# A change to a kernel

A Trainium2 kernel in raw Bass. Each change is traced through the code before it is run; then its result is given, and at the end why.

## The inputs

From the reference program:

~~~python
kernel_name = 'mk_decoder_postln_d1_seqx_r4_51a430'
~~~

The reference program's inputs, by name, type and shape:

~~~text
x: float32 [4, 1024, 256]
ctx_1024: float32 [4, 154, 256]
L0_attn_W_in: float32 [1024, 256]
L0_attn_conv_w: float32 [512, 1, 4]
L0_attn_conv_b: float32 [512]
L0_attn_W_x: float32 [33, 512]
L0_attn_A_log: float32 [512, 16]
L0_attn_D_param: float32 [512]
L0_attn_W_dt: float32 [512, 1]
L0_attn_b_dt: float32 [512]
L0_attn_W_out: float32 [256, 512]
L0_xattn_Wq: float32 [256, 16, 16]
L0_xattn_Wk: float32 [256, 16, 16]
L0_xattn_Wv: float32 [256, 16, 16]
L0_xattn_bq: float32 [16, 16]
L0_xattn_bk: float32 [16, 16]
L0_xattn_bv: float32 [16, 16]
L0_xattn_Wo: float32 [16, 16, 256]
L0_xattn_bo: float32 [256]
L0_ffn_gate_W: float32 [256, 4]
L0_ffn_gate_b: float32 [4]
L0_ffn_W1: float32 [4, 256, 256]
L0_ffn_b1: float32 [4, 256]
L0_ffn_g1: float32 [4, 256]
L0_ffn_be1: float32 [4, 256]
L0_ffn_W2: float32 [4, 256, 256]
L0_ffn_b2: float32 [4, 256]
L0_ffn_g2: float32 [4, 256]
L0_ffn_be2: float32 [4, 256]
~~~

## The kernel

This version passes the check below. Parts that the changes do not touch are left out, as marked.

~~~python
import concourse.bass as bass
from concourse import mybir
from contextlib import ExitStack
import math
import numpy as np
F32 = mybir.dt.float32
BF16 = mybir.dt.bfloat16
ALU = mybir.AluOpType
ACT = mybir.ActivationFunctionType
AX = mybir.AxisListType
P = 128
BATCH, L, DM = 4, 1024, 256
DI, NS, TAPS = 512, 16, 4
CT = DI // P
KT = DM // P
HALF = 512
# ... lines 17 to 19 left out
CPB = L // TC
NCH = BATCH * CPB
CTT = TC // P
# ... lines 23 to 29 left out
NL = L // HALF
NH, HD, S = 16, 16, 154
BLK = 32
HG = P // BLK
G = NH // HG
# ... lines 35 to 38 left out
def mamba_block(nc, x, xT, w_in, w_x, w_out, par, ident_sb, ident, sel_bc, sel_p, c_dram, x1, ahead, s_ahead, ps, early, late, shared,
                w, ctxT):
    with ExitStack() as ctx:
# ... lines 42 to 50 left out
        stage, x1T, kT, kTr, v_sb, v_rem, ctx_sb, qT, neg = (late[n] for n in ("stage", "x1T", "kT", "kTr", "v", "v_rem",
                                                                             "ctx", "qT", "neg"))
# ... lines 53 to 86 left out
        w_ps = ps[:, 7, :]
# ... lines 88 to 115 left out
        s_step = sem("s_step")
        s_abs = sem("s_abs")
        s_sp = sem("s_sp")
        s_dt = sem("s_dt")
        s_u = sem("s_u")
        s_b = sem("s_b")
        s_decay = sem("s_decay")
        s_bu = sem("s_bu")
        s_scan = sem("s_scan")
        s_carry = sem("s_carry")
        s_arg = sem("s_arg")
        s_dA = sem("s_dA")
        s_inj = sem("s_inj")
        s_zero = sem("s_zero")
        s_sc = sem("s_sc")
        s_sum = sem("s_sum")
        s_y = sem("s_y")
        s_yb = sem("s_yb")
        s_yc = sem("s_yc")
        s_out = sem("s_out")
        s_r = sem("s_r")
        s_st = sem("s_st")
        s_mv = sem("s_mv")
        s_nw = sem("s_nw")
        s_ln = sem("s_ln")
        s_norm = sem("s_norm")
# ... lines 142 to 147 stand in the diff
            return r * per + more if b is None else b * (CPB * per) + (r * per + more)
        def shift(i, n):
            return (i[0], i[1] + n)
        def is_first(i):
            return i[0] is None and i[1] == 0
        def loads(i):
            b, r = i
            n = 16 * (r // 2 + 1)
            return n if b is None else b * (16 * CPB // 2) + n
        def tokens(i, more=0, count=TC):
            return bass.ds(at(i, TC, more), count)
        def turns(eng, turn):
            for r in range(NCH):
                turn((None, r), prepare=r + 1 < NCH, finish=r >= 1, settle=r >= 2)
        block = ctx.enter_context(nc.Block())
        @block.sync
        def _(sp):
            def load_xT(k):
                q = k[1] % 2
                sp.dma_start(xT_sb[:, q, :, :], xT[:, tokens(k)].rearrange("(k p) n -> p k n", p=P))\
                  .then_inc(s_xT[q], 16)
            def load_res(k):
                q = k[1] % 2
                sp.dma_start(res[:, q, :, :], x[tokens(k), :].rearrange("(t p) n -> p t n", p=P)).then_inc(s_res[q], 16)
            def load_c(k):
                q = k[1] % 2
# ... lines 174 to 182 left out
            def turn(i, prepare, finish, settle):
                k = shift(i, 1)
                if i[0] is not None or i[1] + 2 < NCH:
# ... lines 186 to 193 left out
                if i[1] == NCH - 2:
                    sp.wait_ge(s_in, 4 * NCH)
                    sp.dma_start(stage[:, :, :], x1[bass.ds(0, L), :].rearrange("(t p) n -> p t n", p=P)).then_inc(s_stage, 16)
                    sp.wait_ge(s_proj, NCH)
# ... lines 198 to 219 left out
            store_x1((None, NCH - 2))
            store_x1((None, NCH - 1))
            sp.wait_ge(s_x1[0], 16 * NCH // 2)
            sp.wait_ge(s_x1[1], 16 * NCH // 2)
        @block.tensor
        def _(pe):
            def in_proj(k, pair):
                q = k[1] % 2
                if pair == 0:
                    pe.wait_ge(s_xT[q], loads(k))
                    if not is_first(k):
                        pe.wait_ge(s_abs, at(k, 2 * CT, 0))
                        pe.wait_ge(s_r, at(k, CTT, 0))
                else:
                    pe.wait_ge(s_xic, at(k, 2, 1))
                for e in range(2):
                    j = 2 * pair + e
                    for c in range(KT):
                        last = nc.tensor.matmul(w_ps[:, e * TC:(e + 1) * TC], w_ssm[:, c, j * P:(j + 1) * P],
                                                xT_sb[:, q, c, :], start=c == 0, stop=c == KT - 1)
                last.then_inc(s_xi, 1)
            def conv(k, pair):
# ... lines 242 to 248 left out
                for e in range(2):
                    j = 2 * pair + e
                    for back in range(TAPS):
                        skip = back if first else 0
                        last = nc.tensor.matmul(w_ps[:, e * TC + skip:(e + 1) * TC], diag_w[:, TAPS - 1 - back, j, :],
                                                xi[:, j, HALO + skip - back:HALO + TC - back],
                                                start=back == 0, stop=back == TAPS - 1, skip_group_check=True)
                last.then_inc(s_in, 1)
            def z_tile(k, t):
                if t == 0:
                    pe.wait_ge(s_xc, at(k, CT, CT))
                else:
                    pe.wait_ge(s_zc, at(k, CTT, t))
                for c in range(KT):
                    last = nc.tensor.matmul(w_ps[:, :], xT_sb[:, k[1] % 2, c, t * P:(t + 1) * P],
                                            w_gate[:, c, :], start=c == 0, stop=c == KT - 1)
                last.then_inc(s_in, 1)
            def project(k):
                pe.wait_ge(s_silu, at(k, 1, 1))
                pe.wait_ge(s_zc, at(k, CTT, CTT))
                for j in range(CT):
                    last = nc.tensor.matmul(w_ps[0:PROJ, 0:TC], w_x_sb[:, j, :], xs[:, k[1] % 2, j, :],
                                            start=j == 0, stop=j == CT - 1)
                last.then_inc(s_proj, 1)
            def step_row(k):
                pe.wait_ge(s_projc, at(k, 2, 2))
                nc.tensor.matmul(w_ps[:, 0:TC], sel_p_sb[:, :], proj[:, k[1] % 2, :], start=True, stop=True)\
                  .then_inc(s_step, 1)
            def y_back(k, t):
                if t == 0:
                    more = k[0] is not None or k[1] + 2 < NCH
                    pe.wait_ge(s_y, at(k, 16, 48))
# ... lines 281 to 287 stand in the diff
                    last = nc.tensor.transpose(w_ps[:, j * P:(j + 1) * P], yg[:, t, j * P:(j + 1) * P], ident_sb[:, :])
                last.then_inc(s_yb, 1)
            def out_tile(k, t):
                if t == 0:
                    pe.wait_ge(s_yc, at(k, CTT, CTT))
                else:
                    pe.wait_ge(s_r, at(k, CTT, 2 * CTT + t))
                for j in range(CT):
                    nc.tensor.matmul(w_ps[:, 0:DM], y_sb[:, t, j * P:(j + 1) * P], w_out_sb[:, j, :],
                                     start=j == 0, stop=False)
                if t == 0:
                    pe.wait_ge(s_res[k[1] % 2], loads(k))
                nc.tensor.matmul(w_ps[:, 0:DM], ident_sb[:, :], res[:, k[1] % 2, t, :], start=False, stop=True)\
                  .then_inc(s_out, 1)
            def b_row(i, n):
                if n == 0:
                    pe.wait_ge(s_split, at(i, 2, 2))
                pe.wait_ge(s_bu, at(i, 4 * NS, 4 * n + 4))
                nc.tensor.matmul(b_ps[n % 2][:, 0:TC], sel_bc_sb[:, n, :], parts[:, i[1] % 2, :], start=True, stop=True)\
                  .then_inc(s_b, 1)
            def add_state(i, n):
                if n == 0:
                    pe.wait_ge(s_y, at(i, 16, 32))
                if n == SKIP_AT:
                    for t in range(CTT):
                        for j in range(CT):
# ... lines 314 to 324 left out
            def context(u):
                half, c = u // KT, u % KT
                if u == 0:
                    pe.wait_ge(s_ahead, len(ahead) * 16)
                    pe.wait_ge(s_stage, 16)
                    pe.wait_ge(s_r, CTT * NCH)
                else:
                    pe.wait_ge(s_xtc, u)
                for t in range(TT // 2):
                    last = nc.tensor.matmul(w_ps[:, t * P:(t + 1) * P], stage[:, half * (TT // 2) + t, c * P:(c + 1) * P],
                                            ident_sb[:, :], start=t == 0, stop=True, is_transpose=True, skip_group_check=True)
                last.then_inc(s_xt, 1)
            def keys(h):
                if h == 0:
                    pe.wait_ge(s_xtc, NL * KT)
                    pe.wait_ge(s_ctx, 16)
                else:
                    pe.wait_ge(s_kp, 2)
                for e in range(2):
                    g = 2 * h + e
                    for c in range(KT):
                        last = nc.tensor.matmul(w_ps[:, e * TC:e * TC + S], w["wk"][:, c, g * P:(g + 1) * P], ctx_sb[:, c, :],
                                                start=c == 0, stop=c == KT - 1)
                last.then_inc(s_kv, 1)
            def query(v):
                half, g = v // G, v % G
                if v == 0:
                    pe.wait_ge(s_kp, G)
                else:
# ... lines 354 to 363 stand in the diff
                pe.wait_ge(s_y, ALL_Y)
                for c in range(KT):
                    nc.tensor.matmul(ps[:, 5, :], ctx_sb[:, c, 0:SM], w["wv"][:, c, :], start=c == 0, stop=c == KT - 1)
                for j in range(HG):
                    for c in range(KT):
                        last = nc.tensor.matmul(
                            ps[BLK * j:BLK * j + SR, 6, 0:P].rearrange("p (g c) -> p g c", c=BLK), ctx_sb[:, c, SM:S],
                            w["wv"][:, c, :].rearrange("p (g j c) -> p g j c", j=HG, c=BLK)[:, :, j, :],
# ... lines 372 to 390 stand in the diff
                        rows = slice(BLK * j, BLK * (j + 1))
                        last = nc.tensor.matmul(ps[:, base + j, m * S:(m + 1) * S], qT[rows, pair + m, t * P:(t + 1) * P],
                                                kT[rows, pair + m, :], start=True, stop=True)
                last.then_inc(s_s1, 1)
            def round_neg(half):
                pe.wait_ge(s_max, TOP * (half + 1))
                for g in range(G):
                    for t in range(TG):
                        last = nc.tensor.transpose(ps[:, g, t * P:(t + 1) * P], neg[:, t * G + g, :], ident_sb[:, :])
                last.then_inc(s_mt, 1)
            def turn(i, prepare, finish, settle):
                k, last = shift(i, 1), shift(i, -1)
                work = []
                if i[1] == NCH - 1:
                    work += [(u, lambda u=u: context(u)) for u in range(NL * KT)]
                    work += [(4, lambda: keys(0)), (5, lambda: keys(1))]
                    work += [(6 + v, lambda v=v: query(v)) for v in range(G)]
                    work += [(14, lambda: query(G)), (15, lambda: query(G + 1))]
                if prepare:
                    work += [(0, lambda: in_proj(k, 0)), (1, lambda: in_proj(k, 1)), (2, lambda: conv(k, 0)),
                             (4, lambda: conv(k, 1)), (5, lambda: z_tile(k, 0)), (6, lambda: z_tile(k, 1)),
                             (8, lambda: project(k)), (9, lambda: step_row(k))]
                if finish:
                    early_by = 0 if prepare else 1
                    work += [(11 - early_by, lambda: y_back(last, 0)), (12 - early_by, lambda: y_back(last, 1)),
                             (13 - early_by, lambda: out_tile(last, 0)), (14 - early_by, lambda: out_tile(last, 1))]
                for n in range(NS):
                    if n + 2 < NS:
                        b_row(i, n + 2)
                    elif prepare:
                        b_row(k, n + 2 - NS)
                    if n >= LAG:
                        add_state(i, n - LAG)
                    elif finish:
                        add_state(last, NS + n - LAG)
                    for place, what in work:
                        if place == n:
                            what()
            pe.sem_inc(s_r, 2 * CTT)
            pe.wait_ge(s_in_w, 16)
            first = (None, 0)
            for pair in range(2):
                in_proj(first, pair)
            pe.wait_ge(s_wc, TAPS * CT)
            for pair in range(2):
                conv(first, pair)
            pe.wait_ge(s_gate_w, 16)
            for t in range(CTT):
                z_tile(first, t)
            pe.wait_ge(s_const, 4 * 16)
            project(first)
            step_row(first)
            b_row(first, 0)
            b_row(first, 1)
            pe.wait_ge(s_par, 2 + CT)
            turns(pe, turn)
# ... lines 447 to 467 stand in the diff
            round_neg(1)
        @block.scalar
        def _(act):
            def take_xi(k, pair):
                if pair == 0 and k[1]:
                    act.wait_ge(s_in, at(k, 4, -2))
                    if k[1] % CPB:
                        nc.scalar.activation(xi[:, :, 0:HALO], xi[:, :, TC:TC + HALO], ACT.Copy).then_inc(s_halo, 1)
                        act.wait_ge(s_halo, k[1] - k[1] // CPB)
                act.wait_ge(s_xi, at(k, 2, pair + 1))
                nc.scalar.activation(xi[:, 2 * pair:2 * pair + 2, HALO:HALO + TC],
                                     w_ps[:, :].rearrange("p (j n) -> p j n", j=2), ACT.Copy).then_inc(s_xic, 1)
            def take_conv(k, h):
                act.wait_ge(s_in, at(k, 4, h + 1))
                if h == 0 and (k[0] is not None or k[1] >= 2):
                    act.wait_ge(s_sum, at(k, NS, RING + 2 - 2 * NS))
                for e in range(2):
                    j = 2 * h + e
                    nc.scalar.activation(xs[:, k[1] % 2, j, :], w_ps[:, e * TC:(e + 1) * TC], ACT.Identity,
                                         bias=col("conv_b", j)).then_inc(s_xc, 1)
            def take_z(k, t):
                act.wait_ge(s_in, at(k, 4, 2 + t + 1))
                nc.scalar.activation(zc[:, t, :], w_ps[:, :], ACT.Copy).then_inc(s_zc, 1)
            def silus(k):
                q = k[1] % 2
                nc.scalar.preload_act_table_set("silu_and_others")
# ... lines 494 to 499 left out
            def copies(k):
                act.wait_ge(s_proj, at(k, 1, 1))
                nc.scalar.activation(proj[:, k[1] % 2, :], w_ps[0:PROJ, 0:TC], ACT.Copy).then_inc(s_projc, 1)
                nc.scalar.activation(lead[:, :], w_ps[0:PARTS * BC, 0:TC], ACT.Identity,
# ... lines 504 to 507 left out
            def next_lead(k):
                act.wait_ge(s_split, at(k, 2, 1))
                nc.scalar.activation(lead[:, :], rest[:, :], ACT.Identity,
                                     scale=par_sb[0:PARTS * BC, MASKS + 1:MASKS + 2]).then_inc(s_lead, 1)
            def terms(k, j):
                if j == 0:
                    act.wait_ge(s_step, at(k, 1, 1))
                nc.scalar.activation(dt_sb[:, k[1] % 2, j, :], w_ps[:, 0:TC], ACT.Abs,
                                     scale=col("W_dt", j), bias=col("b_dt", j)).then_inc(s_abs, 1)
                nc.scalar.activation(relu[:, j, :], w_ps[:, 0:TC], ACT.Relu,
# ... lines 518 to 524 left out
            def take_y_back(k, t):
                act.wait_ge(s_yb, at(k, CTT, t + 1))
                nc.scalar.activation(y_sb[:, t, :], w_ps[:, :], ACT.Copy).then_inc(s_yc, 1)
            def take_sum(k, t):
                act.wait_ge(s_out, at(k, CTT, t + 1))
                nc.scalar.activation(res[:, k[1] % 2, t, :], w_ps[:, 0:DM], ACT.Copy).then_inc(s_r, 1)
            def normalise(k):
                act.wait_ge(s_nw, at(k, 7, 7))
                for t in range(CTT):
                    tile = res[:, k[1] % 2, t, :]
                    nc.scalar.activation(tile, tile, ACT.Identity, scale=rstd[:, t:t + 1],
# ... lines 536 to 548 left out
                            nc.scalar.activation(carry[:, (n - RING) % NS, :], state[:, n % RING, :, TC - 1],
                                                 ACT.Copy).then_inc(s_carry, 1)
                    nc.scalar.activation(decay[:, n % RING, j, 1:], dt_sb[:, i[1] % 2, j, 1:], ACT.Exp,
                                         scale=negA[:, j * NS + n:j * NS + n + 1]).then_inc(s_decay, 1)
            def take_context(u):
                half, c = u // KT, u % KT
                if u == 0:
                    act.wait_ge(s_ahead, len(ahead) * 16)
                    nc.scalar.mul(w["bqk"][:, 0:G], w["bqk"][:, 0:G], HD ** -0.5).then_inc(s_prep, 1)
                act.wait_ge(s_xt, u + 1)
                nc.scalar.activation(x1T[:, c, half * HALF:(half + 1) * HALF], w_ps[:, :], ACT.Copy).then_inc(s_xtc, 1)
            def take_keys(h):
                act.wait_ge(s_kv, h + 1)
                for e in range(2):
                    g = 2 * h + e
                    nc.scalar.activation(kT[:, g, :], w_ps[:, e * TC:e * TC + S], ACT.Identity,
                                         bias=w["bqk"][:, G + g:G + g + 1]).then_inc(s_kp, 1)
            def spare_keys():
                act.wait_ge(s_kp, G)
                act.wait_ge(s_prep, 4)
                for j in range(HG):
                    rows = slice(BLK * j, BLK * (j + 1))
                    nc.scalar.activation(kTr[rows, :, BLK * j:BLK * j + SR], kT[rows, :, SM:S], ACT.Copy).then_inc(s_kvc, 1)
            def take_query(v):
                half, g = v // G, v % G
                act.wait_ge(s_q, v + 1)
                if v == 0:
                    act.wait_ge(s_prep, 4)
                    act.wait_ge(s_sc, RING + (NCH - 1) * NS)
                nc.scalar.activation(qT[:, g, half * HALF:(half + 1) * HALF], w_ps[:, :], ACT.Identity,
                                     scale=HD ** -0.5, bias=w["bqk"][:, g:g + 1]).then_inc(s_qc, 1)
            def turn(i, prepare, finish, settle):
                k, last, old = shift(i, 1), shift(i, -1), shift(i, -2)
                work = []
                if i[1] == NCH - 1:
                    work += [(4 + u, lambda u=u: take_context(u)) for u in range(NL * KT)]
                    work += [(8, lambda: take_keys(0)), (9, lambda: take_keys(1)), (9, lambda: spare_keys())]
                    work += [(10 + v, lambda v=v: take_query(v)) for v in range(G)]
                if settle:
                    work += [(0, lambda: take_sum(old, 0)), (1, lambda: take_sum(old, 1)), (5, lambda: guess(old)),
                             (9, lambda: normalise(old))]
                if prepare:
                    work += [(3, lambda: take_xi(k, 0)), (4, lambda: take_xi(k, 1)), (5, lambda: take_conv(k, 0)), (7, lambda: take_conv(k, 1)), (8, lambda: take_z(k, 0)),
                             (9, lambda: take_z(k, 1)), (10, lambda: silus(k)), (11, lambda: copies(k)),
                             (12, lambda: terms(k, 0)), (12, lambda: terms(k, 1)), (12, lambda: terms(k, 2)),
                             (12, lambda: terms(k, 3)), (12, lambda: softplus(k)),
                             (13, lambda: next_lead(k))]
                if finish:
                    work += [(14, lambda: take_y_back(last, 0)), (15, lambda: take_y_back(last, 1))]
                if prepare:
                    work.append((15, lambda: first_decay(k)))
                for n in range(NS):
                    step(i, n)
                    for place, what in work:
                        if place == n:
                            what()
            act.sem_inc(s_scan, RING * 2)
            act.wait_ge(s_zero, 1)
            act.sem_inc(s_y, 32)
            act.wait_ge(s_par_in, 16)
            nc.scalar.activation(negA[:, :], par_sb[:, 0:CT * NS], ACT.Exp).then_inc(s_par, 1)
            first, last = (None, 0), (None, NCH - 1)
            for pair in range(2):
                take_xi(first, pair)
            for pair in range(2):
                take_conv(first, pair)
            for t in range(CTT):
                take_z(first, t)
            silus(first)
            copies(first)
            for j in range(CT):
                terms(first, j)
            softplus(first)
            next_lead(first)
            first_decay(first)
            act.wait_ge(s_par, 2)
# ... lines 625 to 640 stand in the diff
        def _(pool):
            def make_dt(k):
                q = k[1] % 2
                pool.wait_ge(s_sp, at(k, 2, 2))
                nc.gpsimd.tensor_tensor(dt_sb[:, q, :, :], dt_sb[:, q, :, :], relu[:, :, :], ALU.add).then_inc(s_dt, 1)
            def make_u(k):
                q = k[1] % 2
                pool.wait_ge(s_dt, at(k, 1, 1))
                nc.gpsimd.tensor_tensor(u_sb[:, q, :, :], dt_sb[:, q, :, :], xs[:, q, :, :], ALU.mult).then_inc(s_u, 1)
            def first_arg(k):
                q = k[1] % 2
                if is_first(k):
                    pool.wait_ge(s_par, 2)
                pool.wait_ge(s_dt, at(k, 1, 1))
                nc.gpsimd.tensor_tensor(first_dA[:, q, :, :], dt_sb[:, q, :, 0].unsqueeze(1).to_broadcast([P, NS, CT]),
                                        negA[:, :].rearrange("p (j n) -> p n j", n=NS), ALU.mult).then_inc(s_arg, 1)
            def injections(k, first, last):
                if k[1] % CPB == 0:
                    pool.sem_inc(s_inj, 1)
                    return
                if first == 0:
                    pool.wait_ge(s_dA, at(k, 1, 1))
                pool.wait_ge(s_carry, at(k, NS, last - NS))
                nc.gpsimd.tensor_tensor(inject[:, first:last, :], first_dA[:, k[1] % 2, first:last, :],
                                        carry[:, first:last, :], ALU.mult).then_inc(s_inj, 1)
            def split(k, step):
# ... lines 667 to 674 left out
            def variance(k):
# ... lines 676 to 681 left out
                nc.gpsimd.tensor_tensor(newt[:, :], newt[:, :], half, ALU.mult).then_inc(s_mv, 1)
# ... lines 683 to 689 left out
            def newton(k):
# ... lines 691 to 695 left out
                nc.gpsimd.tensor_tensor(newt[:, :], newt[:, :], half, ALU.mult).then_inc(s_nw, 1)
# ... lines 697 to 704 left out
            def turn(i, prepare, finish, settle):
# ... lines 706 to 714 left out
                if i[1] == NCH - 1:
# ... lines 716 to 730 left out
            half, one_half, per_dm, eps, minus_half = (coef[:, c, :] for c in range(5))
# ... lines 732 to 734 left out
            first, last = (None, 0), (None, NCH - 1)
# ... lines 736 to 746 left out
        def _(dve):
# ... lines 748 to 755 left out
            def moments(k, t):
                q = k[1] % 2
                dve.wait_ge(s_r, at(k, CTT, 2 * CTT + t + 1))
# ... lines 759 to 770 left out
            def add_carry(i, n, h):
# ... lines 772 to 776 left out
                elif m == 2 * (NS - RING):
# ... lines 778 to 791 left out
            def step(i, n, prepare, between):
                make_bu(i, n, 1)
                between(4 * n)
                scans(i, n, 0)
                add_carry(i, n, 1)
                between(4 * n + 1)
                if n + 1 < NS:
                    make_bu(i, n + 1, 0)
                elif prepare:
                    make_bu(shift(i, 1), 0, 0)
                between(4 * n + 2)
                scans(i, n, 1)
                if n + 1 < NS:
                    add_carry(i, n + 1, 0)
                elif prepare:
                    add_carry(shift(i, 1), 0, 0)
                between(4 * n + 3)
            def turn(i, prepare, finish, settle):
                last, old = shift(i, -1), shift(i, -2)
                work = []
                if finish:
                    work += [(4 * 2 + 1, lambda: take_y(last))]
                if settle:
                    work += [(4 * 0 + 3, lambda: moments(old, 0)), (4 * 1 + 3, lambda: moments(old, 1))]
                def between(place):
                    for p, what in work:
                        if p == place:
                            what()
# ... lines 820 to 826 stand in the diff
                nc.vector.tensor_reduce(neg[:, u:u + 2, :].rearrange("p m (j c) -> p j m c", c=BLK)[:, :, :, HD],
                                        ps[:, base:base + HG, 0:2 * S].rearrange("p j (m n) -> p j m n", n=S),
                                        AX.X, ALU.max).then_inc(s_max, 1)
            def round_neg(half):
                q = qT[:, :, half * HALF:(half + 1) * HALF]
                dve.wait_ge(s_mt, half + 1)
                nc.vector.tensor_tensor(q, q, ps[:, 0:G, :], ALU.subtract).then_inc(s_qm, 1)
            def values():
                dve.wait_ge(s_kv, 3)
                nc.vector.tensor_tensor(v_sb[:, :, :].rearrange("p h c -> p (h c)"), ps[:, 5, :], w["bv"][:, :],
                                        ALU.add).then_inc(s_kvc, 2)
                for j in range(HG):
                    rows = slice(BLK * j, BLK * j + SR)
                    nc.vector.tensor_tensor(
                        v_rem[rows, :, BLK * j:BLK * (j + 1)], ps[rows, 6, 0:P].rearrange("p (g c) -> p g c", c=BLK),
                        w["bv"][rows, :].rearrange("p (g j c) -> p g j c", j=HG, c=BLK)[:, :, j, :],
                        ALU.add).then_inc(s_kvc, 1)
            dve.sem_inc(s_bu, 8)
            dve.sem_inc(s_sc, RING)
            dve.wait_ge(s_par_in, 16)
            dve.wait_ge(s_ident, 16)
            for j in range(CT):
                for tap in range(TAPS - 1, -1, -1):
                    nc.vector.tensor_scalar(diag_w[:, tap, j, :], ident_sb[:, :], col("conv_w", j, tap), None,
                                            ALU.mult).then_inc(s_wc, 1)
            dve.wait_ge(s_par, 1)
            nc.vector.tensor_scalar(negA[:, :], negA[:, :], -1.0, None, ALU.mult).then_inc(s_par, 1)
            dve.wait_ge(s_const, 4 * 16)
            for j in range(CT):
                nc.vector.tensor_scalar(diag_D[:, j, :], ident_sb[:, :], col("D", j), None, ALU.mult).then_inc(s_par, 1)
            first, last = (None, 0), (None, NCH - 1)
            make_bu(first, 0, 0)
            turns(dve, turn)
            for t in range(CTT):
                moments(shift(last, -1), t)
# ... lines 862 to 867 stand in the diff
            round_max(5)
            moments(last, 1)
# ... lines 870 to 876 stand in the diff
def attn_ffn_block(nc, x1, ctxT, ident_sb, w, ps, late, shared, g2, be2, bias_rows, before, out):
    U = G * NL
    NT = TT // TG
    with ExitStack() as ctx:
        def sb(name, shape, dt=F32):
            return ctx.enter_context(nc.sbuf_tensor(name, shape, dt))
        def sem(name):
            return ctx.enter_context(nc.semaphore(name))
        wq_sb, wk_sb, wv_sb, wo_sb, w1_sb, w2_sb = (w[n] for n in ("wq", "wk", "wv", "wo", "w1", "w2"))
        bqk_sb, bv_sb, swap_sb, gw_sb, gb_sb = (w[n] for n in ("bqk", "bv", "swap", "gw", "gb"))
        lnp_sb = w["lnp"]
        g2_sb = sb("g2_sb", [P, E * DM])
        be2_sb = sb("be2_sb", [P, E * DM])
        before_sb = sb("before_sb", [P, E * E])
        biases = sb("biases", [P, 2, E * DM])
        xa = sb("xa", [P, TT, DM])
        stage, x1T, kT, kTr, v_sb, v_rem, ctx_sb, qT, neg, oT, xt = (late[n] for n in ("stage", "x1T", "kT", "kTr", "v", "v_rem",
                                                                                     "ctx", "qT", "neg", "oT", "xt"))
        xT = x1T
        big = sb("big", [P, 2, TG, E * DM])
        pT_rem = sb("pT_rem", [P, 2, HALF])
        hT = sb("hT", [P, E * KT, HALF])
        pT = hT
        raw = sb("raw", [P, 2, HALF])
        lnd = sb("lnd", [P, 2, HALF])
        stats = sb("stats2", [P, TG * E, 6])
# ... lines 903 to 917 left out
        s_stage, s_ctx, s_xt, s_xtc, s_kv, s_kvc, s_q, s_qc, s_s1, s_max, s_mt, s_qm = (
# ... lines 919 to 932 left out
        s_r = sem("a_r")
# ... lines 934 to 957 left out
        TRB = KT * NL
# ... lines 959 to 975 left out
        def _(sp):
# ... lines 977 to 988 left out
            def turn(b, more, tail):
                if more:
# ... lines 991 to 994 left out
                    sp.wait_ge(s_r, b * TT + TT)
# ... lines 996 to 1002 left out
        def _(pe):
            def transposes(src, bank, done):
                for u in range(NL * KT):
                    half, k = u // KT, u % KT
                    for i in range(TG):
                        last = nc.tensor.matmul(ps[:, bank + u, i * P:(i + 1) * P],
                                                src[:, half * TG + i, k * P:(k + 1) * P], ident_sb[:, :],
# ... lines 1010 to 1034 left out
            def query(b, half, g):
                v = half * G + g
                if v == 0:
                    pe.wait_ge(s_xtc, b * TRB + TRB)
                elif v >= G:
                    pe.wait_ge(s_qc, b * U + v - G + 1)
                for k in range(KT):
                    last = nc.tensor.matmul(ps[:, 4 + g, :], wq_sb[:, k, g * P:(g + 1) * P],
                                            x1T[:, k, half * HALF:(half + 1) * HALF], start=k == 0, stop=k == KT - 1)
                last.then_inc(s_q, 1)
            def round_max(b, r, base, free):
                if r == 0:
                    pe.wait_ge(s_kvc, b * KVB + KVB)
                if r > free:
                    pe.wait_ge(s_max, b * RB + r - free)
                if r == HB:
                    pe.wait_ge(s_qm, b * NL + 1)
                t, pair = r // 2, 2 * (r % 2)
                if r % HB < 2:
                    pe.wait_ge(s_qc, b * U + (r // HB) * G + pair + 2)
                for m in range(2):
                    for j in range(HG):
                        rows = slice(BLK * j, BLK * (j + 1))
                        last = nc.tensor.matmul(ps[:, base + j, m * S:(m + 1) * S], qT[rows, pair + m, t * P:(t + 1) * P],
                                                kT[rows, pair + m, :], start=True, stop=True)
                last.then_inc(s_s1, 1)
            def round_neg(b, half, base):
                pe.wait_ge(s_max, b * RB + HB * (half + 1))
                for g in range(G):
                    for i in range(TG):
                        last = nc.tensor.transpose(ps[:, base + g, i * P:(i + 1) * P], neg[:, i * G + g, :], ident_sb[:, :])
                last.then_inc(s_mt, 1)
            def one_round(b, what, base=4, free=0):
                kind, r = what
                if kind == "max":
                    round_max(b, r, base, free)
                else:
                    round_neg(b, r, base)
            def turn(b, more, tail):
                def scores(u):
                    g, half = u // NL, u % NL
                    tokens = slice(half * HALF, (half + 1) * HALF)
                    if u == 0:
                        pe.wait_ge(s_qm, b * NL + NL)
# ... lines 1079 to 1082 left out
                    for j in range(HG):
                        rows = slice(BLK * j, BLK * (j + 1))
                        last = nc.tensor.matmul(ps[:, j, :], kT[rows, g, 0:SM], qT[rows, g, tokens], start=True, stop=True)
# ... lines 1086 to 1088 left out
                    nc.tensor.matmul(ps[:, 4, :], kTr[:, g, :], qT[:, g, tokens], start=True, stop=True).then_inc(s_s2, 1)
                def values(u):
                    g = u // NL
                    pe.wait_ge(s_exp, b * 3 * U + 3 * u + 3)
                    if u >= 2:
                        pe.wait_ge(s_raw, b * U + u - 1)
                    nc.tensor.matmul(ps[:, 5 + u % 2, :], v_rem[:, g, :], pT_rem[:, u % 2, :],
                                     start=True, stop=False, skip_group_check=True)
                    for j in range(HG):
                        last = nc.tensor.matmul(ps[BLK * j:BLK * (j + 1), 5 + u % 2, :], v_sb[:, HG * g + j, :],
                                                pT[:, HG * (u % 2) + j, :], start=False, stop=True,
                                                skip_group_check=True)
                    last.then_inc(s_pv, 1)
# ... lines 1102 to 1112 left out
                for u in range(U + 2):
                    if u < U:
                        scores(u)
                    if 1 <= u <= U:
                        values(u - 1)
# ... lines 1118 to 1128 left out
                for t in range(TG, TT):
                    pe.wait_ge(s_r, b * TT + t - 3)
                    project(t, range(G))
                work = rounds() if more else []
                if more:
                    context(b + 1)
                    pe.wait_ge(s_r, b * TT + TT)
                    keys_values(b + 1, 0)
                    for g in range(G):
                        query(b + 1, 0, g)
                    for g in range(G):
                        query(b + 1, 1, g)
                        one_round(b + 1, work.pop(0), base=0)
                    pe.wait_ge(s_max, (b + 1) * RB + EARLY)
                def gate():
                    for t in range(TT):
                        for k in range(KT):
                            last = nc.tensor.matmul(ps[:, 7, HALF - TT * E + t * E:HALF - TT * E + (t + 1) * E],
# ... lines 1147 to 1152 left out
                if more:
                    pe.wait_ge(s_qc, (b + 1) * U + U)
                gate()
                for t in range(TT):
                    pe.wait_ge(s_pre, b * 2 * TT + t + 1)
                    for h in range(2):
                        dst = ps[:, 2 * (t % 2) + h, :]
                        for k in range(KT):
                            last = nc.tensor.matmul(dst, xT[:, k, t * P:(t + 1) * P], w1_sb[:, k, h * HALF:(h + 1) * HALF],
# ... lines 1162 to 1170 left out
                if more:
                    pe.wait_ge(s_qm, (b + 1) * NL + NL)
# ... lines 1173 to 1201 left out
        def _(act):
            def copy_transposed(b, dst, bank, ready, done):
                for u in range(NL * KT):
                    half, k = u // KT, u % KT
                    act.wait_ge(ready, b * TRB + u + 1)
                    nc.scalar.activation(dst[:, k, half * HALF:(half + 1) * HALF], ps[:, bank + u, :],
                                         ACT.Copy).then_inc(done, 1)
            def query(b, u):
                half, g = u // G, u % G
                act.wait_ge(s_q, b * U + u + 1)
                nc.scalar.activation(qT[:, g, half * HALF:(half + 1) * HALF], ps[:, 4 + g, :], ACT.Identity,
                                     scale=HD ** -0.5, bias=bqk_sb[:, g:g + 1]).then_inc(s_qc, 1)
# ... lines 1214 to 1219 left out
            def weigh_tile(b, n, i, pairs):
                if i == 0 and 0 in pairs:
                    act.wait_ge(s_shift, b * NT + (n + 1))
                for e in pairs:
                    c = i * E + e
                    tile = big[:, n, i, e * DM:(e + 1) * DM]
                    last = nc.scalar.activation(tile, tile, ACT.Identity, scale=scale2[:, c:c + 1], bias=shift2[:, c:c + 1])
                if E - 1 in pairs:
                    last.then_inc(s_n2, 1)
            def turn(b, more, tail):
# ... lines 1230 to 1238 left out
                def preset(t):
                    if t < 2:
                        act.wait_ge(s_ytc, b * TRB + TRB)
                    elif t < TT + 2:
# ... lines 1243 to 1265 left out
                if more:
                    copy_transposed(b + 1, x1T, 4, s_xt, s_xtc)
                    guess(b, 0, cols0)
                    for u in range(U):
                        query(b + 1, u)
# ... lines 1271 to 1331 left out
        def _(dve):
# ... lines 1333 to 1359 left out
            def keys_values(b, bank):
                dve.wait_ge(s_kv, b * 3 + 3)
                keys = ps[:, bank:bank + 2, :].rearrange("p a (g n) -> p (a g) n", n=256)
                nc.vector.tensor_tensor(kT[:, :, :], keys[:, :, 0:S], bqk_sb[:, G:2 * G].unsqueeze(2).to_broadcast([P, G, S]),
                                        ALU.add).then_inc(s_kvc, 1)
                dve.wait_ge(s_kvc, b * KVB + 1)
                for j in range(HG):
                    rows = slice(BLK * j, BLK * (j + 1))
                    nc.vector.tensor_copy(kTr[rows, :, BLK * j:BLK * j + SR], kT[rows, :, SM:S]).then_inc(s_kvc, 1)
                nc.vector.tensor_tensor(v_sb[:, :, :].rearrange("p h c -> p (h c)"), ps[:, bank + 2, :], bv_sb[:, :],
                                        ALU.add).then_inc(s_kvc, 1)
                for j in range(HG):
                    rows = slice(BLK * j, BLK * j + SR)
                    nc.vector.tensor_tensor(
                        v_rem[rows, :, BLK * j:BLK * (j + 1)], ps[rows, bank + 3, 0:P].rearrange("p (g c) -> p g c", c=BLK),
                        bv_sb[rows, :].rearrange("p (g j c) -> p g j c", j=HG, c=BLK)[:, :, j, :],
                        ALU.add).then_inc(s_kvc, 1)
            def round_max(b, r, base):
                u = (r % HB) * 2
                dve.wait_ge(s_s1, b * RB + r + 1)
                nc.vector.tensor_reduce(neg[:, u:u + 2, :].rearrange("p m (j c) -> p j m c", c=BLK)[:, :, :, HD],
                                        ps[:, base:base + HG, 0:2 * S].rearrange("p j (m n) -> p j m n", n=S),
                                        AX.X, ALU.max).then_inc(s_max, 1)
            def round_neg(b, half, base):
                q = qT[:, :, half * HALF:(half + 1) * HALF]
                dve.wait_ge(s_mt, b * NL + half + 1)
                nc.vector.tensor_tensor(q, q, ps[:, base:base + G, :], ALU.subtract).then_inc(s_qm, 1)
            def one_round(b, what, base=4):
                kind, r = what
                if kind == "max":
                    round_max(b, r, base)
                else:
                    round_neg(b, r, base)
# ... lines 1393 to 1420 left out
            def gate_scores(b):
                dve.wait_ge(s_gate, b + 1)
                nc.vector.tensor_tensor(sc[:, :, :], ps[:, 7, HALF - TT * E:HALF].rearrange("p (t e) -> p t e", e=E),
# ... lines 1424 to 1459 left out
            def turn(b, more, tail):
# ... lines 1461 to 1465 left out
                def divide(u):
                    g, half = u // NL, u % NL
                    dve.wait_ge(s_lnd, b * 2 * U + 2 * u + 2)
                    nc.vector.tensor_tensor(oT[:, g, half * HALF:(half + 1) * HALF], raw[:, u % 2, :], lnd[:, u % 2, :],
# ... lines 1470 to 1485 left out
                for t in range(TT):
                    dve.wait_ge(s_proj, b * TT + t + 1)
                    nc.vector.tensor_tensor(xt[:, t, :], xa[:, t, :], ps[:, t % 4, 0:DM], ALU.add).then_inc(s_r, 1)
                    dve.wait_ge(s_r, b * TT + t + 1)
# ... lines 1490 to 1502 left out
                for r in range(EARLY if more else 0):
                    one_round(b + 1, work.pop(0), base=0)
# ... lines 1505 to 1581 left out
def decoder_block(nc, x, xT, w_in, w_x, w_out, par, ident, sel_bc, sel_p, ctxT, wq, wk, wv, wo, bqk, bv, swap,
                  w1, w2, gw, gb, lnp, bias_rows, g2, be2, before, out):
    c_dram = nc.dram_tensor("c_scratch", (NCH * NS, TC), F32).ap()
    x1 = nc.dram_tensor("x1_scratch", (BATCH * L, DM), F32).ap()
    channels = lambda a: a.rearrange("(k p) n -> p k n", p=P)
    with ExitStack() as ctx:
# ... lines 1588 to 1591 left out
        ps = ctx.enter_context(nc.psum_tensor("ps", [P, 8, HALF], F32))
# ... lines 1593 to 1612 left out
        late["qT"], late["oT"] = views(c_area, (G, L), (G, L))
# ... lines 1614 to 1617 left out
        for name, shape, source in (
                ("wq", [P, KT, G * P], channels(wq)), ("bqk", [P, 2 * G], bqk), ("wk", [P, KT, G * P], channels(wk)),
# ... lines 1620 to 1642 left out
    before = np.tri(E, k=-1, dtype=np.float32).reshape(E * E)
    return dict(ident=np.eye(P, dtype=np.float32), sel_bc=sel_bc, sel_p=sel_p, swap=swap, before=before)
def _layout(inputs):
# ... lines 1646 to 1667 left out
    return dict(
# ... lines 1669 to 1671 left out
        wq=heads(xatt("Wq")), wk=heads(xatt("Wk")), wv=heads(xatt("Wv")), wo=wo.reshape(NH * BLK, DM),
# ... lines 1673 to 1678 left out
_ARGS = ["x", "xT", "w_in", "w_x", "w_out", "par", "ident", "sel_bc", "sel_p", "ctxT", "wq", "wk", "wv", "wo",
# ... lines 1680 to 1694 left out
~~~

## The check

Each version is built for the chip and then run in the instruction-level simulator with its race detector on. The run must end, and the outputs must be finite and agree with the reference within bounds. A version can fail by a data race, a semaphore race, a deadlock, NaN or inf, wrong values, a read of memory that it has not written, or a refusal by the build. The simulator fills memory that was never written with NaN and refuses most reads of bytes that still belong to an earlier tile. The race detector takes semaphore waits and drains, with what follows from them, as order. Queue order serves between TensorE's matmuls and transposes, except in the row-tile case below; on another engine it does not order a compute instruction's write after an earlier compute instruction's read, whatever the distance. It also counts as data races, when nothing orders them, two engines on one PSUM bank and 32-partition quadrant, reads included; two matmuls from different row tiles of one tiling mode into one bank and quadrant; and two Pool instructions in which different Q7 cores both read or both write the same 16 partitions, the cores being counted from each operand's start partition. A wait on an engine's compute instruction covers its earlier compute instructions. Most reads of SBUF or PSUM bytes last written under another tensor's name are refused, padding included.

## Change 1, to the kernel above

~~~diff
--- before.py
+++ after.py
@@ -142,6 +142,8 @@
         s_prep, s_stage, s_ctx, s_xt, s_xtc, s_kv, s_kp, s_kvc, s_q, s_qc, s_s1, s_max, s_mt, s_qm = (
             shared[n] for n in ("prep", "stage", "ctx", "xt", "xtc", "kv", "kp", "kvc", "q", "qc", "s1", "max", "mt", "qm"))
         TOP = TT // 2 * G // 2
+        def max_bank(r):
+            return 0 if r < TOP - 1 or r > TOP and r % 2 else 4
         ALL_SCANS, ALL_Y, ALL_SUMS = (RING + NCH * NS) * 2, 32 + 16 * NCH, 2 * CTT + CTT * NCH
         def at(i, per, more=0):
             b, r = i
@@ -281,7 +283,7 @@
                     pe.wait_ge(s_abs, at(k, 2 * CT, 6 * CT) if more else 2 * CT * NCH)
                     if not more:
                         pe.wait_ge(s_r, at(k, CTT, 2 * CTT))
-                        pe.wait_ge(s_qc, G + 2 * (k[1] - NCH + 2))
+                        pe.wait_ge(s_qc, G + 3 * (k[1] - NCH + 2))
                 else:
                     pe.wait_ge(s_yc, at(k, CTT, t))
                 for j in range(CT):
@@ -354,10 +356,8 @@
                     pe.wait_ge(s_qc, v)
                 if v == G:
                     pe.wait_ge(s_r, ALL_SUMS - CTT)
-                elif v == G + 2:
-                    pe.wait_ge(s_r, ALL_SUMS)
                 for c in range(KT):
-                    last = nc.tensor.matmul(w_ps[:, :], w["wq"][:, c, g * P:(g + 1) * P],
+                    last = nc.tensor.matmul(ps[:, 7 if v < G + 2 else 4, :], w["wq"][:, c, g * P:(g + 1) * P],
                                             x1T[:, c, half * HALF:(half + 1) * HALF], start=c == 0, stop=c == KT - 1)
                 last.then_inc(s_q, 1)
             def values():
@@ -372,19 +372,22 @@
                             start=c == 0, stop=c == KT - 1)
                 last.then_inc(s_kv, 1)
             def round_max(r):
-                base = 0 if r < TOP else 4 * (r % 2)
                 if r == 0:
                     pe.wait_ge(s_scan, ALL_SCANS)
                     pe.wait_ge(s_qc, G)
-                elif r < TOP:
+                elif r < TOP - 1:
                     pe.wait_ge(s_max, r)
+                elif r == TOP - 1:
+                    pe.wait_ge(s_r, ALL_SUMS)
+                    pe.wait_ge(s_qc, NL * G)
+                    pe.wait_ge(s_kvc, 10)
                 elif r == TOP:
+                    pe.wait_ge(s_max, r)
+                elif r == TOP + 1:
                     pe.wait_ge(s_qm, 1)
-                    pe.wait_ge(s_qc, NL * G)
-                elif r == TOP + 1:
-                    pe.wait_ge(s_kvc, 10)
                 else:
                     pe.wait_ge(s_max, r - 1)
+                base = max_bank(r)
                 t, pair = r // 2, 2 * (r % 2)
                 for m in range(2):
                     for j in range(HG):
@@ -447,21 +450,21 @@
             last = (None, NCH - 1)
             add_state(last, NS - 2)
             round_max(0)
+            query(G + 2)
             add_state(last, NS - 1)
             round_max(1)
             y_back(last, 0)
+            values()
             round_max(2)
             y_back(last, 1)
             round_max(3)
             out_tile(last, 0)
+            query(G + 3)
             round_max(4)
             out_tile(last, 1)
             round_max(5)
-            query(G + 2)
             round_max(6)
-            query(G + 3)
             round_max(7)
-            values()
             round_neg(0)
             for r in range(TOP, 2 * TOP):
                 round_max(r)
@@ -625,16 +628,15 @@
             turns(act, turn)
             for t in range(CTT):
                 take_sum(shift(last, -1), t)
-            take_query(G)
-            take_query(G + 1)
+            for v in range(G, G + 3):
+                take_query(v)
             guess(shift(last, -1))
             take_y_back(last, 0)
             take_y_back(last, 1)
             normalise(shift(last, -1))
-            for t in range(CTT):
-                take_sum(last, t)
-            take_query(G + 2)
+            take_sum(last, 0)
             take_query(G + 3)
+            take_sum(last, 1)
             guess(last)
             normalise(last)
         @block.gpsimd
@@ -820,7 +822,7 @@
                 for n in range(NS):
                     step(i, n, prepare, between)
             def round_max(r):
-                base, u = 0 if r < TOP else 4 * (r % 2), (r % TOP) * 2
+                base, u = max_bank(r), (r % TOP) * 2
                 if r == 0:
                     dve.wait_ge(s_prep, 4)
                 dve.wait_ge(s_s1, r + 1)
@@ -862,6 +864,7 @@
             round_max(0)
             round_max(1)
             take_y(last)
+            values()
             for r in range(2, 5):
                 round_max(r)
             moments(last, 0)
@@ -870,7 +873,6 @@
             round_max(6)
             round_max(7)
             round_neg(0)
-            values()
             for r in range(TOP, 2 * TOP):
                 round_max(r)
             round_neg(1)
~~~

### Trace

1. Hunks in order.
   - Helper `max_bank(r)`: base 0 or 4 for the score rounds.
   - `y_back`: the last chunk's `s_qc` threshold goes from G+2 to G+3.
   - `query`: the `s_r >= ALL_SUMS` wait goes. The output becomes `ps[:, 7 if v < G + 2 else 4, :]`.
   - TensorE `round_max`: waits regrouped, base from `max_bank`.
   - TensorE tail: `query(G+2)`, `query(G+3)` and `values()` move earlier.
   - ScalarE tail: `take_query(G..G+2)` together, `take_query(G+3)` between the two `take_sum(last, ·)`.
   - VectorE `round_max`: base from `max_bank`.
   - VectorE tail: `values()` moves to just after `take_y(last)`.

2. Constants. `w_ps[:, :]` splits as j=2 by TC, so TC=256, CTT=2, CPB=4, NCH=16. TT=8, G=4, so TOP=8. `ALL_Y = 32+256 = 288` and `ALL_SUMS = 4+32 = 36`. `w_ps = ps[:, 7, :]` is bank 7.

3. `max_bank` by hand. r=0..6 gives 0, r=7 gives 4, r=8 gives 4, r=9 gives 0, r=10 gives 4, r=11 gives 0, r=15 gives 0. Both engines call the same function, so writer and reader agree on the base.

4. Are the round banks free when rewritten?
   - r=1..6 wait `s_max >= r`, so banks 0-3 have been reduced.
   - r=7 writes banks 4-7. It waits `s_r >= 36` (bank 7 sums copied), `s_qc >= 8` (all queries copied) and `s_kvc >= 10`. The last counts 4 from `spare_keys`, 2 from the main value add and 4 from the remainders: 10.
   - `round_neg(0)` waits `s_max >= 8` and takes banks 0-3.
   - r=8 waits `s_max >= 8`, which clears banks 4-7.
   - r=9 reuses banks 0-3 after `s_qm >= 1`, the VectorE subtract that read them.
   - r=10 waits `s_max >= 9`, which is r=8's reduction; r=11 waits 10, and so on.
   No conflict lies in the rounds.

5. Could r=8 reuse `neg` too early? VectorE runs `round_neg(0)`, waiting `s_mt >= 1`, before its `round_max(8)`. That semaphore follows the TensorE transposes which read `neg`, so the write is ordered.

6. Bank 4 for `query(6)`. TensorE reaches it after `round_max(0)`, which waited `s_scan >= ALL_SCANS`. `add_state(last, 15)` is still to come. Whether its accumulators touch bank 4 depends on left-out lines. `values` guards banks 5 and 6 with `s_y >= ALL_Y`, which fits accumulators there, but nothing printed settles bank 4.

7. Is there a deadlock in the new tail?
   - `query(6)` waits `s_qc >= 6`, met by `take_query(5)`, which follows `take_sum(14, ·)` on ScalarE.
   - `y_back(last, 0)` waits `s_y >= 288`, met by VectorE's `take_y(last)` after rounds 0 and 1, both issued earlier on TensorE. It also waits `s_qc >= 4+3*(15-14) = 7`, met by `take_query(6)`, which ScalarE runs before `take_y_back`.
   - For chunk 14 the threshold is 4+3*0 = 4, as before.
   - TensorE `values()` needs only `s_y`, already met. VectorE `values()` waits `s_kv >= 3`, with keys giving 2 and values 1.
   - `query(7)` waits `s_qc >= 7`, met.
   - `round_max(7)` needs `take_sum(last, 1)`, whose `out_tile(last, 1)` is earlier in the queue.
   Every wait has an earlier producer.

8. Who reads bank 4 after queries 6 and 7? The consumer is `take_query(v)`, outside every hunk. The diff prints no hunk between the one at 447 and the one at 625, so nothing between them changes. Its printed source is `nc.scalar.activation(qT[:, g, half * HALF:(half + 1) * HALF], w_ps[:, :], ACT.Identity, ...)`. It always reads bank 7, while queries 6 and 7 write bank 4.

9. v=6. `take_query(6)` waits `s_q >= 7` and reads bank 7, which still holds query 5. The next bank 7 writer is `y_back(last, 0)`, held by `s_qc >= 7`, so this read is ordered. It puts group 1's projection, with group 2's bias, in `qT[:, 2, 512:1024]`: finite but wrong.

10. v=7. The ScalarE order is `take_sum(last, 0)`, `take_query(7)`, `take_sum(last, 1)`. The TensorE order is `out_tile(last, 0)`, `query(7)` into bank 4, `round_max(4)`, `out_tile(last, 1)` into `w_ps[:, 0:DM]` of bank 7.
   Does anything hold `out_tile(last, 1)` until `take_query(7)` has read bank 7? Its only wait is `pe.wait_ge(s_r, at(k, CTT, 2 * CTT + t))` = 30+5 = 35. The start gives 4, chunks 0..14 give 30, and `take_sum(last, 0)` gives the 35th. That increment comes before `take_query(7)` and says nothing of it. `round_max(4)` before it waits only `s_max >= 4`, from VectorE, whose round 3 depends on TensorE's `s_s1` and not on this ScalarE read.

11. The reverse direction: `take_query(7)` waits `s_q >= 8`, raised by `query(7)`, which is issued before `out_tile(last, 1)`. So the read need not follow the write either. `s_qc >= 8` is waited for only at `round_max(7)`, after the write. A ScalarE read and TensorE writes of bank 7, all quadrants, are therefore unordered. The Trainium skill's PSUM page says two engines on one bank and quadrant at once raise a collision, with wrong data for the reader. With the reader in bank 4 as the schedule assumes, this pair would not meet.

12. Moved `values()` on VectorE: it writes `v_sb` and `v_rem` earlier. Their views and other users of that area lie in left-out lines, so no claim rests on them. The operands are unchanged, so legality is too.

13. Weighing. The build should accept the kernel, and no wait cycle was found. Two faults come from `take_query` still reading `w_ps`. Wrong queries for groups 2 and 3 of the second half would show only when outputs are compared. The unordered pair on bank 7 between `take_query(7)` and `out_tile(last, 1)` exists on every schedule and is met during the run. The forecast is a data race on PSUM bank 7, with wrong values behind it.

Verdict before the run: it fails with a data race (chance of passing: 2 in 100).

### Result

The version failed with a data race.

~~~text
PsumBankConflict: PSUM bank conflict (core 0): Activation READ(ps) and the earlier PE WRITE(ps) both use PSUM bank 7, partitions 0-31, and nothing orders them: the earlier instruction is PE instruction #3335 and engine Activation is only synchronized with PE instructions through #3325.
Prior Instruction I-4463 :  PE Matmult out=[dt.float32@ps_set+3584:[[4096, 128], [1, 256]]] in=[dt.float32@w_out_sb_set+256:[[1024, 128], [1, 256]], dt.float32@y_sb_set+640:[[1024, 128], [1, 128]]] start_tensor_calc=False stop_tensor_calc=False tile_size=(128, 128) tile_position=(0, 0) 
Current Instruction I-7137 : ACT Activation wait:S[a_q]>=8 out=[dt.float32@c_area_set+3584:[[8192, 128], [1, 512]]] in=[dt.float32@ps_set+3584:[[4096, 128], [1, 512]], dt.float32@bqk_sb_set+3:[[8, 128], [1, 1]], 0.25, 0] func=ActivationFunctionType.Identity  update:S[a_qc]++1
~~~

## Trying a fix

Steps 8 to 11 found it. The Activation read I-7137, with a_q>=8 and ps_set+3584, is `take_query(7)` on bank 7. PE #3335, I-4463, is `out_tile(last, 1)`; order reaches only #3325. The reader must take bank 4, where `query` writes for v=6 and v=7.

~~~diff
--- before.py
+++ after.py
@@ -579,5 +579,5 @@
                     act.wait_ge(s_prep, 4)
                     act.wait_ge(s_sc, RING + (NCH - 1) * NS)
-                nc.scalar.activation(qT[:, g, half * HALF:(half + 1) * HALF], w_ps[:, :], ACT.Identity,
+                nc.scalar.activation(qT[:, g, half * HALF:(half + 1) * HALF], ps[:, 7 if v < G + 2 else 4, :], ACT.Identity,
                                      scale=HD ** -0.5, bias=w["bqk"][:, g:g + 1]).then_inc(s_qc, 1)
             def turn(i, prepare, finish, settle):
~~~

Reader and writer now use the same bank for every v. `query(7)` overwrites bank 4 only after `s_qc >= 7`, and `round_max(7)` waits for `s_qc >= 8`, so both reads of bank 4 are closed, and bank 7 is left to `out_tile`. No count changes. What remains is left-out code: an earlier user of bank 4, or an area shared with `v_sb` and `v_rem`, now written earlier. Both likely hold, since `s_scan >= ALL_SCANS` precedes `query(6)`. Chance of passing: 88 in 100.

The patched version passed the check.

The pass confirms that the data race is gone and that the values agree with the reference; it was not run on a chip. The patch cures the fault: `take_query` reads the bank that `query` writes, so no wait is added and no part of the change is given up. The forecast's "likely" for bank 4 and for `v_sb` and `v_rem` rested on left-out lines; no run tested those hunks alone.

## Why change 1 failed

The deciding rule, in the check's text and the Trainium skill's PSUM page, is that two engines on one PSUM bank and quadrant must be ordered. Before the change, query 7 was written and read in bank 7 after `s_r >= ALL_SUMS`, with `out_tile(last, 1)` already done. A chip would be harmed: a collision error if the accesses overlap, and wrong query values in any case, since the reader never takes bank 4 (not run).

The trace in hindsight. Steps 8, 10 and 11 decided it, and they hold: the unchanged reader, the 35th `s_r` increment that precedes the read, and `s_q >= 8`, which does not cover the later write.

Step 6 left bank 4 open because the accumulator lines are left out; the patched version's pass shows no conflict there in this check. Its pass also bears out the absence of a wait cycle in step 7 and the moved `values()` of step 12. The second fault, wrong values from steps 9 and 13, was not reached by the failing run; the patched version does not have it.

To carry over. When a change moves a matmul's output to another PSUM bank, check that the engine which copies it out reads that same bank, and that later writers of the old bank are still held behind any read left there.
